# Residual path and query-copy rework in the attention pipeline: folding the two output halves on TensorE, moving the query copy to ScalarE, and shrinking a staging buffer

A Trainium2 kernel in raw Bass, reviewed for correctness before it was run.

## The reference

~~~python
import numpy as np
import jax
import jax.numpy as jnp
def _softmax(x, axis=-1):
    return jax.nn.softmax(x, axis=axis)
def _gelu(x):
    return jax.nn.gelu(x, approximate=True)
def _silu(x):
    return jax.nn.silu(x)
def _sigmoid(x):
    return jax.nn.sigmoid(x)
def _layernorm(x, axis=-1, eps=1e-05):
    m = jnp.mean(x, axis=axis, keepdims=True)
    v = jnp.var(x, axis=axis, keepdims=True)
    return (x - m) / jnp.sqrt(v + eps)
def _scatter_add(tgt, idx, src, axis=0):
    return tgt.at[idx].add(src)
def _segment_sum(src, seg, n):
    return jax.ops.segment_sum(src, seg, n)
kernel_name = 'mk_metaformer_d1_conv_nhwc256_r4_10b186'
def setup_inputs(seed: int=0):
    np.random.seed(seed)
    _w = jnp.asarray
    def _rec_inputs():
        import jax
        import jax.numpy as jnp
        _gk = jax.random.key(seed)
        x = -0.000125 + 0.9999 * jax.random.normal(jax.random.fold_in(_gk, 1), (32, 16, 16, 64), jnp.float32)
        return x
    x = _rec_inputs()
    def _L0_conv_setup():
        import jax, jax.numpy as jnp
        import numpy as np
        from jax import lax
        HEADS, DK, DV, WSZ = (8, 32, 32, 8)
        SCALE = DK ** (-0.5)
        def _conv(t, w):
            return lax.conv_general_dilated(t, w, (1, 1), 'SAME', dimension_numbers=('NHWC', 'HWIO', 'NHWC'))
        key = jax.random.key(seed)
        ks = jax.random.split(key, 8)
        B, H, W, C = (32, 16, 16, 64)
        s1 = 1.0 / np.sqrt(C)
        s3 = 1.0 / np.sqrt(9 * C)
        return {'x': jax.random.normal(ks[0], (B, H, W, C), jnp.float32), 'w_q': jax.random.normal(ks[1], (1, 1, C, DK * HEADS), jnp.float32) * s1, 'w_k': jax.random.normal(ks[2], (1, 1, C, DK * HEADS), jnp.float32) * s1, 'w_v': jax.random.normal(ks[3], (1, 1, C, DV * HEADS), jnp.float32) * s1, 'w_local': jax.random.normal(ks[4], (3, 3, DV * HEADS, DV * HEADS), jnp.float32) * s3, 'b_local': jnp.zeros((DV * HEADS,), jnp.float32), 'w_out': jax.random.normal(ks[5], (1, 1, DV * HEADS, C), jnp.float32) * s1, 'b_out': jnp.zeros((C,), jnp.float32)}
    _L0_conv_all = _L0_conv_setup()
    _L0_conv_in = {k: v for k, v in _L0_conv_all.items() if k in ('w_q', 'w_k', 'w_v', 'w_local', 'b_local', 'w_out', 'b_out')}
    del _L0_conv_all
    def _L0_ffn_setup():
        import jax, jax.numpy as jnp
        import numpy as np
        TOP_K = 2
        key = jax.random.key(seed)
        ks = jax.random.split(key, 4)
        B, L, D, H, E = (8, 1024, 64, 256, 8)
        s = 0.02
        return {'x': jax.random.normal(ks[0], (B, L, D), jnp.float32), 'Wg': jax.random.normal(ks[1], (D, E), jnp.float32) * s, 'bg': jnp.zeros((E,), jnp.float32), 'W1': jax.random.normal(ks[2], (E, D, H), jnp.float32) * s, 'b1': jnp.zeros((E, H), jnp.float32), 'W2': jax.random.normal(ks[3], (E, H, D), jnp.float32) * s, 'b2': jnp.zeros((E, D), jnp.float32)}
    _L0_ffn_all = _L0_ffn_setup()
    _L0_ffn_in = {k: v for k, v in _L0_ffn_all.items() if k in ('Wg', 'bg', 'W1', 'b1', 'W2', 'b2')}
    del _L0_ffn_all
    return {'x': x, 'L0_conv_w_q': _L0_conv_in['w_q'], 'L0_conv_w_k': _L0_conv_in['w_k'], 'L0_conv_w_v': _L0_conv_in['w_v'], 'L0_conv_w_local': _L0_conv_in['w_local'], 'L0_conv_b_local': _L0_conv_in['b_local'], 'L0_conv_w_out': _L0_conv_in['w_out'], 'L0_conv_b_out': _L0_conv_in['b_out'], 'L0_ffn_Wg': _L0_ffn_in['Wg'], 'L0_ffn_bg': _L0_ffn_in['bg'], 'L0_ffn_W1': _L0_ffn_in['W1'], 'L0_ffn_b1': _L0_ffn_in['b1'], 'L0_ffn_W2': _L0_ffn_in['W2'], 'L0_ffn_b2': _L0_ffn_in['b2']}
def reference(x, L0_conv_w_q, L0_conv_w_k, L0_conv_w_v, L0_conv_w_local, L0_conv_b_local, L0_conv_w_out, L0_conv_b_out, L0_ffn_Wg, L0_ffn_bg, L0_ffn_W1, L0_ffn_b1, L0_ffn_W2, L0_ffn_b2):
    import jax
    import jax.numpy as jnp
    def _L0_conv_ref(x, w_q, w_k, w_v, w_local, b_local, w_out, b_out):
        import jax, jax.numpy as jnp
        import numpy as np
        from jax import lax
        HEADS, DK, DV, WSZ = (8, 32, 32, 8)
        SCALE = DK ** (-0.5)
        def _conv(t, w):
            return lax.conv_general_dilated(t, w, (1, 1), 'SAME', dimension_numbers=('NHWC', 'HWIO', 'NHWC'))
        B, H, W, C = x.shape
        nx, ny = (H // WSZ, W // WSZ)
        q = _conv(x, w_q)
        k = _conv(x, w_k)
        v = _conv(x, w_v)
        local_out = _conv(v, w_local) + b_local
        def to_windows(t, d):
            t = t.reshape(B, nx, WSZ, ny, WSZ, HEADS, d)
            return t.transpose(0, 1, 3, 5, 2, 4, 6).reshape(B * nx * ny, HEADS, WSZ * WSZ, d)
        qw, kw, vw = (to_windows(q, DK), to_windows(k, DK), to_windows(v, DV))
        dots = jnp.einsum('bhid,bhjd->bhij', qw, kw) * SCALE
        attn = jax.nn.softmax(dots, axis=-1)
        out = jnp.einsum('bhij,bhjd->bhid', attn, vw)
        out = out.reshape(B, nx, ny, HEADS, WSZ, WSZ, DV)
        out = out.transpose(0, 1, 4, 2, 5, 3, 6).reshape(B, H, W, HEADS * DV)
        out = out + local_out
        out = _conv(out, w_out) + b_out
        return out
    def _L0_ffn_ref(x, Wg, bg, W1, b1, W2, b2):
        import jax, jax.numpy as jnp
        import numpy as np
        TOP_K = 2
        B, L, D = x.shape
        E = W1.shape[0]
        xf = x.reshape(-1, D)
        gate_logits = xf @ Wg + bg
        top_w, top_i = jax.lax.top_k(gate_logits, TOP_K)
        top_w = jax.nn.softmax(top_w, axis=-1)
        w_dense = jnp.sum(jax.nn.one_hot(top_i, E, dtype=xf.dtype) * top_w[..., None], axis=1)
        out = jnp.zeros_like(xf)
        for e in range(E):
            h = jax.nn.gelu(xf @ W1[e] + b1[e], approximate=False)
            out = out + w_dense[:, e:e + 1] * (h @ W2[e] + b2[e])
        return out.reshape(B, L, D)
    def _gn(v, G=32, eps=1e-05):
        B_, H_, W_, C_ = v.shape
        g = v.reshape(B_, H_, W_, G, C_ // G)
        m = jnp.mean(g, axis=(1, 2, 4), keepdims=True)
        s = jnp.var(g, axis=(1, 2, 4), keepdims=True)
        return ((g - m) / jnp.sqrt(s + eps)).reshape(v.shape)
    def _ln_c(v, eps=1e-06):
        m = jnp.mean(v, axis=-1, keepdims=True)
        s = jnp.var(v, axis=-1, keepdims=True)
        return (v - m) / jnp.sqrt(s + eps)
    def _ln_t(v, eps=1e-05):
        m = jnp.mean(v, axis=-1, keepdims=True)
        s = jnp.var(v, axis=-1, keepdims=True)
        return (v - m) / jnp.sqrt(s + eps)
    def _to_tokens(v):
        B_, H_, W_, C_ = v.shape
        return v.reshape(B_, H_ * W_, C_)
    def _from_tokens(t, like):
        return t.reshape(like.shape)
    x = x + _L0_conv_ref(_ln_c(x), L0_conv_w_q, L0_conv_w_k, L0_conv_w_v, L0_conv_w_local, L0_conv_b_local, L0_conv_w_out, L0_conv_b_out)
    t = _to_tokens(x)
    t = t + _L0_ffn_ref(_ln_t(t), L0_ffn_Wg, L0_ffn_bg, L0_ffn_W1, L0_ffn_b1, L0_ffn_W2, L0_ffn_b2)
    x = _from_tokens(t, x)
    return x
_drawn_inputs = setup_inputs
def setup_inputs(seed=0):
    import zlib
    import numpy as np
    out = dict(_drawn_inputs(seed))
    spreads = {'L0_conv_b_local': (0.0, 0.1),
     'L0_conv_b_out': (0.0, 0.34),
     'L0_ffn_bg': (0.0, 0.654),
     'L0_ffn_b1': (0.0, 0.8),
     'L0_ffn_b2': (0.0, 0.492)}
    factors = {'L0_ffn_Wg': 3.725, 'L0_ffn_W1': 8.0, 'L0_ffn_W2': 8.0}
    for name, (base, spread) in spreads.items():
        noise = np.random.default_rng([zlib.crc32(name.encode()), seed]).standard_normal(out[name].shape)
        drawn = base * np.exp(spread * noise) if base else spread * noise
        out[name] = jnp.asarray(drawn.astype(out[name].dtype))
    for name, factor in factors.items():
        out[name] = (out[name] * factor).astype(out[name].dtype)
    return out
~~~

## The kernel before

This version passed the check below.

Parts that the change does not touch are left out, as marked.

~~~python
import itertools
import numpy as np
import concourse.bass as bass
from concourse import mybir
from contextlib import ExitStack
F32 = mybir.dt.float32
F16 = mybir.dt.float16
U32 = mybir.dt.uint32
ACT = mybir.ActivationFunctionType
ALU = mybir.AluOpType
AX = mybir.AxisListType
B, HI, WI, C = 32, 16, 16, 64
HEADS, DK, WSZ = 8, 32, 8
HC = HEADS * DK
E, HID = 8, 256
P = 128
WT = WSZ * WSZ
NT = B * HI * WI // P
TG = 4
NG = NT // TG
GT = TG * P
IG = GT // (HI * WI)
PAIRS = HEADS // 2
TAPS = 9
PADW = WI + 4
PADH = HI + 2
KH = HID // P
BT = 2 * TG
CLS = E * (E - 1) // 2
CAP = NT * P
DYN = NT - 1
BLOCKS = CLS + DYN
NOROW = NT * P
ROW = 2 * C + 4
# ... lines 35 to 37 left out
REC = R_B2 + C // 2
SLOTS = 22
REACH = 6
LANES = 16
GANG = 4
EPS_C, EPS_T = 1e-6, 1e-5
SCALE = DK ** -0.5
XS = 16.0
WS = 16.0
# ... lines 47 to 50 left out
def real(g):
    return 0 <= g < NG
def is_step(g, s):
    return g == s
def tile(g, u):
    return sh(g, u // TG), u % TG
def idx(g, per, extra=0):
    return at(g, per, extra)
def wait(eng, sem, value):
# ... lines 60 to 64 left out
TP = (TAPS + 1) // 2
QT = NT // 4
LOADS = (0, QT // 2, QT, 2 * QT, 3 * QT, NT)
LAST = NG + 3
BATCH = [(2 * b, 2) for b in range(NG // 2)]
NB = len(BATCH)
LATE = NG // 2 - 3
SHARED = NG // 2 - 2
def stats_slot(b):
    return 4 * (BATCH[b][0] + BATCH[b][1] + 1) + 2
STEADY = dict(norm=(1, 2, 3), halves=(4, 5, 6, 7), low=(6, 8), turned=9, xs=10, gate=11, gate_out=11, logits=11, top=(12, 12),
              index=(13, 13), classes=(13, 14), tanh=15, ranks=15, ranks_out=15, weights=16, place=17,
              send=(18, 19, 20, 21, 22, 23, 24, 25))
PLANS = {b: STEADY for b in range(3)}
# ... lines 79 to 92 left out
EARLY = 5
FIRST = TG * (BATCH[EARLY][0] + BATCH[EARLY][1]) - CLS
REST = DYN - FIRST
HEAD = 7
TABLE = FIRST + 5
# ... lines 98 to 103 left out
PAIR_OF = list(itertools.combinations(range(E), 2))
def groups(b):
    return range(BATCH[b][0], BATCH[b][0] + BATCH[b][1])
def tiles_of(b):
    return range(TG * BATCH[b][0], TG * (BATCH[b][0] + BATCH[b][1]))
def program(nc, x, w_qk, w_vh, w_v, w_local, b_local, w_out, b_out, wg, bg, w1, b2, w2b1, cst, cst16, rows_hbm, out):
    ctx = ExitStack()
    with ctx:
        def sb(name, shape, dt=F32):
            return ctx.enter_context(nc.sbuf_tensor(name, shape, dt))
        def sem(name):
            return ctx.enter_context(nc.semaphore(name))
        ident = sb("ident", [P, P])
        ident16 = sb("ident16", [P, P], F16)
        sel16 = sb("sel16", [P, 2, P], F16)
        both16 = sb("both16", [P, 2, C], F16)
        cst_sb = sb("cst_sb", [P, 6, CLS])
        seq16 = sb("seq16", [P, 2, P], F16)
        ones32 = sb("ones32", [P, CLS])
        wqkT = sb("wqkT", [DK, HEADS, 3, C])
        wvTh = sb("wvTh", [DK, HEADS, C])
        wvT = sb("wvT", [P, 2, C])
        wloc = sb("wloc", [P, 2, TAPS, HC])
        wo_sb = sb("wo_sb", [P, 2, C])
        wo_h = sb("wo_h", [DK, HEADS, C])
        vl = sb("vl", [P, TP, HC])
        vlT = sb("vlT", [P, TP, 2, P])
        rows = sb("rows", [3, P])
        cols = sb("cols", [P, 3])
        ybias = sb("ybias", [P, 1])
        bg_sb = sb("bg_sb", [P, E])
        g_hi = sb("g_hi", [P, HEADS * C], F16)
# ... lines 136 to 139 left out
        wg_sb = sb("wg_sb", [P, E])
        wg_hl = sb("wg_hl", [P, 2, E], F16)
        x_sb = sb("x_sb", [P, NT, C])
        rowb = sb("rowb", [P, NT, ROW])
        st = sb("st", [P, NT, 6])
        mean = sb("mean", [P, NT])
        rstd = sb("rstd", [P, NT])
        va = sb("va", [P, NT])
        vb = sb("vb", [P, NT])
        vc = sb("vc", [P, NT])
        xn = sb("xn", [P, 2, TG, C])
        xc = sb("xc", [P, 2, TG, C])
        hl = sb("hl", [P, 2, TG, 2, C], F16)
        xsp = sb("xsp", [P, 3, IG, PADH, PADW], F16)
        bd = sb("bd", [P, 2, TG * 2, 2, WT])
        bt = sb("bt", [P, 2, TG * 2, P])
        aa = sb("aa", [P, 2, PAIRS, GT])
        sc = sb("sc", [P, 2, HEADS, WT])
        pe_ = sb("pe_", [P, 2, HEADS, WT])
        pn = sb("pn", [P, 2, HEADS * WT])
        pt = sb("pt", [P, 2, PAIRS, P])
        mx = sb("mx", [P, 2, HEADS])
        sm = sb("sm", [P, 2, HEADS])
        rs = sb("rs", [P, 2, HEADS])
        zs = sb("zs", [P, 2, TG, PAIRS, P])
        ys = sb("ys", [P, 2, GT])
        cv32 = ys[:].rearrange("p b t -> p (b t)")[0:C, 0:TAPS * C]
        tmp = sb("tmp", [P, 2, TG, C])
        g32 = tmp[:].rearrange("p b t c -> p (b t c)")
        vp = sb("vp", [P, 4, BT])
        vs = sb("vs", [P, 4, BT])
# ... lines 171 to 193 left out
        tcol = sb("tcol", [P, 4])
        tb = sb("tb", [P, 8])
        tbu = sb("tbu", [3, DYN], U32)
        zrow = sb("zrow", [P, ROW])
        lastu = sb("lastu", [1, CLS], U32)
        wl = wloc[:].rearrange("p k t o -> p (k t o)")
        w1s = wl[:, 0:E * HID].rearrange("p (e n) -> p e n", e=E)
        b2s = wl[:, E * HID:E * (HID + C)].rearrange("p (e c) -> p e c", e=E)
        rec16 = wrec[:].bitcast(F16)
        row16 = rowb[:].bitcast(F16)
        x1 = rowb[:, :, C:2 * C]
        def records(flat, first, count):
            return [flat[:, first + k * 2 * REC:first + (k + 1) * 2 * REC].rearrange("p (x r) -> p x r", x=2) for k in range(count)]
        zf = zs[:].rearrange("p b t a c -> p (b t a c)")
        xq = bd[:, :, :, 0]
        xw = bt[:, :, :, 0:C]
        xr = zf[:, 0:SLOTS * ROW].rearrange("p (s r) -> p s r", s=SLOTS)
        xt0 = SLOTS * ROW
        xtt = zf[:, xt0:xt0 + 3 * C].bitcast(F16).rearrange("p (s n) -> p s n", s=3)
        ob = bt[:].rearrange("p b t j -> p (b t j)")[:, 0:LANES * C].rearrange("p (s c) -> p s c", s=LANES)
        af = aa[:].rearrange("p b a t -> p (b a t)")
        hh = af[:, 0:2 * 4 * P].rearrange("p (s q n) -> p s q n", s=2, q=4)
        wcur = (records(x_sb[:].rearrange("p t c -> p (t c)"), 0, 4) + records(wl, 0, 5) + records(af, 2 * 4 * P, 3)
                + records(bd[:].rearrange("p b t k j -> p (b t k j)"), 0, 2)
                + [records(t[:].rearrange("p b h j -> p (b h j)"), 0, 1)[0] for t in (sc, pe_, pt)]
                + records(pn[:].rearrange("p b n -> p (b n)"), 0, 1)
                + records(rowb[:].rearrange("p t r -> p (t r)"), 0, 10))
        RING = len(wcur)
        SENT_FROM = RING - 10
        banks = [ctx.enter_context(nc.psum_tensor(f"bank{i}", [P, 512], F32)) for i in range(8)]
        wqk_in = sem("wqk_in")
# ... lines 225 to 231 left out
        x_in = [sem(f"x_in{i}") for i in range(len(LOADS) - 1)]
        ident_ready = sem("ident_ready")
        g_done = sem("g_done")
        g_halves = sem("g_halves")
# ... lines 236 to 358 left out
        def _(sp):
            def load_x(k):
                tiles = slice(LOADS[k], LOADS[k + 1])
                sp.dma_start(x_sb[:, tiles, :], x_tiles[:, tiles, :]).then_inc(x_in[k], 16)
            load_x(0)
            sp.dma_start(wvTh[:], w_vh).then_inc(wv_in, 16)
# ... lines 365 to 384 left out
            for j in range(BLOCKS):
# ... lines 386 to 402 left out
                start = starts[(d if d is not None and d < FIRST else k if d is None else d - FIRST) % GANG]
                sp.dma_start(xr[:, j % SLOTS], rows_hbm[bass.ds(start, P), :]).then_inc(row_in[j % SLOTS], 16)
        @block.gpsimd
        def _(pool):
            nc.gpsimd.memset(ident[:], 0.0).then_inc(pool_step, 1)
            nc.gpsimd.memset(ones32[:], 1.0).then_inc(ident_ready, 1)
            pool.wait_ge(pool_step, 1)
            nc.gpsimd.affine_select(out=ident[:], in_=ident[:], compare_op=ALU.not_equal, fill=1.0, base=0,
                                    pattern=[[-1, P]], channel_multiplier=1).then_inc(ident_ready, 1)
            pool.wait_ge(ident_ready, 2)
            nc.gpsimd.tensor_copy(ident16[:], ident[:]).then_inc(ident_ready, 1)
            for w in range(2):
                pool.wait_ge(ident_ready, 3 + w)
                nc.gpsimd.tensor_copy(sel16[:, w].rearrange("p (k a c) -> p k a c", k=2, c=WSZ),
                                      ident16[:].rearrange("p (a n c) -> p a n c", n=2, c=WSZ)[:, :, w].unsqueeze(1)
                                      .broadcast_to([P, 2, WSZ, WSZ])).then_inc(ident_ready, 1)
            for k in range(2):
                rows_k = slice(k * C, (k + 1) * C)
                pool.wait_ge(ident_ready, 5 + k)
                nc.gpsimd.tensor_copy(both16[rows_k], ident16[rows_k, rows_k].unsqueeze(1).broadcast_to([C, 2, C])).then_inc(ident_ready, 1)
            pool.wait_ge(ident_ready, 7)
            nc.gpsimd.memset(xsp[:], 0.0).then_inc(zeroed, 1)
            nc.gpsimd.memset(half_pow[:], -0.5).then_inc(rows_set, 1)
            nc.gpsimd.memset(zrow[:, 0:2 * C + 2], 0.0).then_inc(rows_set, 1)
            nc.gpsimd.iota(zrow[:, 2 * C + 2:ROW].bitcast(U32), [[0, 2]], base=NOROW, channel_multiplier=0).then_inc(rows_set, 1)
            nc.gpsimd.iota(rowb[:, :, 2 * C + 2:ROW].bitcast(U32), [[P, NT], [0, 2]], base=0, channel_multiplier=1).then_inc(rows_set, 1)
            def before_normalise(g, u):
                if u == 1:
                    wait(pool, norm_ready, at(g, 1, 0))
                    if is_step(g, 2):
                        pool.wait_ge(rstd_ready, 2)
                    if is_step(g, 4):
                        pool.wait_ge(rstd_ready, 3)
                if u == 2:
                    wait(pool, half_ready, at(g, 2, 1))
                    wait(pool, x16_done, at(g, 1, -1))
                    wait(pool, xswap_done, at(g, 1, -1))
            def normalise(g, u):
                b = g % 2
                def of_tile(a):
                    return a[:, bass.ds(idx(g, TG), TG)].unsqueeze(2).broadcast_to([P, TG, C])
                if u == 1:
                    nc.gpsimd.tensor_tensor(xc[:, b], x_sb[:, bass.ds(idx(g, TG), TG), :], of_tile(mean), ALU.subtract).then_inc(half_ready, 1)
                if u == 2:
                    nc.gpsimd.tensor_tensor(xn[:, b], xc[:, b], of_tile(rstd), ALU.mult).then_inc(xn_ready, 1)
                    nc.gpsimd.tensor_tensor(hl[:, b, :, 0, :], xc[:, b], of_tile(rstd), ALU.mult).then_inc(half_ready, 1)
                if u == 3:
                    wait(pool, xn_ready, at(g, 1, 0))
                    wait(pool, half_ready, at(g, 2, 2))
                    nc.gpsimd.tensor_tensor(hl[:, b, :, 1, :], xn[:, b], hl[:, b, :, 0, :], ALU.subtract).then_inc(norm_ready, 1)
            pool_n = [0]
# ... lines 454 to 456 left out
            def linked():
                pool.wait_ge(ln2_step, pool_n[0])
            def token_norm(b, part):
                n = TG * BATCH[b][1]
# ... lines 461 to 463 left out
                if part == 0:
                    wait(pool, stats2_ready, groups(b)[-1] + 1)
                    if b == 0:
                        pool.wait_ge(rows_set, 4)
                    link(nc.gpsimd.tensor_tensor(a, me, mo, ALU.subtract))
                    link(nc.gpsimd.tensor_tensor(v, qe, qo, ALU.add))
# ... lines 470 to 491 left out
            def power(b):
                n = TG * BATCH[b][1]
                pool.wait_ge(power_in, b - SHARED + 1)
                nc.gpsimd.tensor_tensor(vs[:, 3, 0:n], vs[:, 2, 0:n], half_pow[:, 0:n], ALU.pow).then_inc(power_out, 1)
            def low_half(g):
                tiles = slice(g * TG, (g + 1) * TG)
                wait(pool, high2_ready, g + 1)
                nc.gpsimd.tensor_tensor(row16[:, tiles, C:2 * C], xn2[:, g % 2], row16[:, tiles, 0:C],
                                        ALU.subtract).then_inc(norm2_ready, 1)
            def send(b, k):
                t = tiles_of(b)[k]
                if k == 0:
                    wait(pool, pos_ready, b + 1)
                    wait(pool, weights_ready, b + 1)
                    wait(pool, norm2_ready, groups(b)[-1] + 1)
                    if b == 0:
                        pool.wait_ge(filled, 16)
                nc.gpsimd.indirect_dma_start(out=rows_hbm, out_offset=bass.IndirectOffsetOnAxis(ap=posu[:, t:t + 1], axis=0),
                                             in_=rowb[:, t], in_offset=None, bounds_check=CLS * CAP - 1,
                                             oob_is_err=False).then_inc(sent[int(b > EARLY)], 16)
            def body(g):
                nn = sh(g, 2)
                for u in range(TG):
# ... lines 515 to 525 left out
                    if real(t):
                        if real(nn):
                            before_normalise(nn, u)
                            normalise(nn, u)
                        wait(pool, rs_ready, at(t, TG, v + 1))
                        wait(pool, pt_done, at(t, TG, v - 1))
                        nc.gpsimd.tensor_tensor(pn[:, v % 2, :].rearrange("p (h j) -> p h j", h=HEADS), pe_[:, v % 2],
                                                rs[:, v % 2].unsqueeze(2).broadcast_to([P, HEADS, WT]), ALU.mult).then_inc(pn_ready, 1)
# ... lines 534 to 537 left out
            for j in range(BLOCKS):
                wait(pool, comb_ready, j + 1)
                if full_of(j) is None:
                    k = j - FIRST
                    pool.wait_ge(masked, k + 1)
                    idx_j = oidx[:, k:k + 1]
                else:
# ... lines 545 to 548 left out
            for k in range(LANES):
                pool.wait_ge(stored[k], 16 * len(range(k, BLOCKS, LANES)))
        @block.scalar
        def _(act):
# ... lines 553 to 580 left out
            def second_xs(b):
                n = TG * BATCH[b][1]
                wait(act, xt2_done, b + 1)
                wait(act, gate_done, b)
                nc.scalar.copy(xs2[:, 0:n * P], rt_bank(b)[:].bitcast(F16)[:, 0:n * P]).then_inc(xs2_ready, 1)
            def gate_out(b):
                n = TG * BATCH[b][1]
                wait(act, gate_done, b + 1)
                wait(act, lg_ready, b - 1)
                nc.scalar.copy(gx[:, b % 2, 0:n], gate_words(b).rearrange("p (t k e) -> p t k e", t=n, k=2)).then_inc(gate_out_ready, 1)
            def gate_tanh(b):
                n = TG * BATCH[b][1]
# ... lines 593 to 595 left out
            def ranks_out(b):
                n = TG * BATCH[b][1]
                wait(act, rank_done, b + 1)
                wait(act, pos_ready, b)
                nc.scalar.copy(rk[:, 0:n + 1], rank_words(b).rearrange("p (t k) -> p t k", k=CLS)).then_inc(rank_ready, 1)
            def conv_weights_out(u):
                if u == 0:
                    for j in range(2):
                        act.wait_ge(vl_done, j + 1)
                        nc.scalar.copy(vl[:, 2 * j:2 * j + 2], vlb[j][:].rearrange("p (m o) -> p m o", m=2)).then_inc(vl_ready, 1)
                if u == 1:
                    act.wait_ge(vl_done, 3)
                    nc.scalar.copy(vl[0:C, TP - 1], vlb[2][0:C, 0:HC]).then_inc(vl_ready, 1)
                for j in range(2):
                    if u == j + 1:
                        act.wait_ge(vlT_done, j + 1)
                        nc.scalar.copy(vlT[:, 2 * j:2 * j + 2], vltb[j][:].rearrange("p (m a c) -> p m a c", m=2, a=2)).then_inc(vlT_ready, 1)
                if u == 2:
                    act.wait_ge(vlT_done, 3)
                    nc.scalar.copy(vlT[:, TP - 1, :, 0:C], vltb[2][:, 0:2 * C].rearrange("p (a c) -> p a c", a=2)).then_inc(vlT_ready, 1)
                if u == 3:
                    act.wait_ge(cw_done, 1)
# ... lines 618 to 620 left out
            def keys_out(nxt, pr):
                wait(act, a_done, at(nxt, PAIRS, pr + 1))
                wait(act, dots_done, at(nxt, TG, -TG))
                dst = aa[:, nxt % 2, pr, :].rearrange("p (n ty c) -> p ty n c", n=2, c=WSZ)
                nc.scalar.mul(dst, turn[a_turn[pr]][:].rearrange("p (ty n c) -> p ty n c", n=2, c=WSZ), 1.0 / WS).then_inc(a_ready, 1)
            def values_out(g, u):
                t, v = tile(g, u - 4)
                if real(t):
                    wait(act, z_done, at(t, TG, v + 1))
                    wait(act, att_done, at(t, 1, -1))
                    nc.scalar.copy(zs[:, t % 2, v], zb[:].rearrange("p (a b) -> p a b", a=PAIRS)).then_inc(z_ready, 1)
            def body(g):
                nxt = sh(g, 1)
                for u in range(TG):
# ... lines 635 to 637 left out
                    values_out(g, u)
                    for b, k in due("xs", g, u):
                        if b <= 4:
                            second_xs(b)
# ... lines 642 to 644 left out
                    if u == 1 and real(nxt):
                        wait(act, x16_done, at(nxt, 1, 1))
                        wait(act, conv_done, at(nxt, 1, -2))
                        if is_step(nxt, 0):
                            act.wait_ge(zeroed, 1)
                        src = half(turn[X16])
                        nc.scalar.copy(xsp[:, nxt % 3, :, 1:1 + HI, 2:2 + WI],
                                       src.rearrange("p (m y c) -> p m y c", m=IG, y=HI)).then_inc(xsp_ready, 1)
                    t, v = tile(g, u - 3)
                    if real(t):
                        wait(act, pt_done, at(t, TG, v + 1))
                        wait(act, z_done, at(t, TG, v - 1))
                        nc.scalar.copy(pt[:, v % 2], ptb[:].rearrange("p (a b) -> p a b", a=PAIRS)).then_inc(pt_ready, 1)
                    if u == 1 and real(nxt):
                        for b, k in due("ranks_out", g, u):
                            ranks_out(b)
                    if u == 2 and real(nxt):
                        keys_out(nxt, 0)
                        keys_out(nxt, 1)
                    t, v = tile(g, u)
                    if real(t):
                        wait(act, sub_ready, at(t, TG, v + 1))
                        wait(act, pn_ready, at(t, TG, v - 1))
                        wait(act, sum_ready, at(t, TG, v - 1))
                        nc.scalar.activation(pe_[:, v % 2], sc[:, v % 2], ACT.Exp,
                                             scale=SCALE / XS / XS).then_inc(exp_ready, 1)
                    if is_step(g, 0):
                        conv_weights_out(u)
                    if is_step(g, -1) and u == 3:
                        act.wait_ge(sq_in, 2)
                        nc.scalar.sqrt(vb[:, QT // 2:QT], va[:, QT // 2:QT]).then_inc(sq_done, 1)
                    if is_step(g, 2) and u == 1:
                        act.wait_ge(sq_in, 3)
                        nc.scalar.sqrt(vb[:, QT:], va[:, QT:]).then_inc(sq_done, 1)
                    if is_step(g, 3):
                        if u == 0:
                            act.wait_ge(w1_in, 16 * 3)
                        nc.scalar.mul(rec16[:, 2 * u:2 * u + 2, 0:HID], w1s[:, 2 * u:2 * u + 2], WS).then_inc(w1_high, 1)
                        if u == 3:
                            nc.scalar.copy(rec16[:, :, 2 * R_B2:2 * REC], b2s).then_inc(w1_high, 1)
                    prv = sh(g, -2)
                    if u == 0 and real(prv):
                        wait(act, att_done, at(prv, 1, 1))
                        wait(act, yt_done, at(prv, 1, -1))
                        nc.scalar.activation(ys[:, prv % 2, :], attb[:], ACT.Identity, scale=1.0 / (XS * WS), bias=ybias[:, 0:1]).then_inc(y_ready, 1)
                    if u == 1 and real(g):
                        wait(act, z_done, at(g, TG, -TG))
                        wait(act, xswap_done, at(g, 1, 1))
                        src = turn[XSWAP][:].rearrange("p (n t c) -> p t n c", n=2, t=TG)
                        nc.scalar.copy(xw[:, g % 2].rearrange("p (t n) c -> p t n c", n=2), src).then_inc(xw_ready, 1)
                    for b, k in due("xs", g, u):
                        if b > 4:
# ... lines 697 to 708 left out
            def rows_t(j):
                wait(act, xt3_done, j + 1)
                wait(act, hid_done, 2 * (j - 2))
                nc.scalar.copy(xtt[:, j % 3], half(xtb[j % 2])[:, 0:P]).then_inc(xt3_ready, 1)
            nc.scalar.activation(ybias[:], ybias[:], ACT.Gelu)
            rows_t(0)
# ... lines 715 to 725 left out
        def _(dve):
# ... lines 727 to 758 left out
            def statistics(lo, hi):
                dve.wait_ge(x_in[max(k for k in range(len(x_in)) if LOADS[k] <= lo)], 16)
                for v in range(lo, hi):
                    nc.vector.bn_stats(st[:, v, :], x_sb[:, v, :]).then_inc(stats1_ready, 1)
            statistics(0, QT // 2)
            dve.wait_ge(stats1_ready, QT // 2)
            variance(EPS_C, 0, QT // 2)
            rsqrt(1, 0, QT // 2)
            def normalise(g, src, hb):
                b = g % 2
                for v in range(TG):
# ... lines 770 to 946 left out
            def body(g):
                nxt, prv2, nn = sh(g, 1), sh(g, -2), sh(g, 2)
                if is_step(g, -1):
                    dve.wait_ge(wvo_done, 1)
                    nc.vector.tensor_scalar(wvo[:], banks[0][:, 0:PAIRS * C].rearrange("p (a c) -> p a c", a=PAIRS),
                                            WS, None, ALU.mult).then_inc(wvo_ready, 1)
                if is_step(g, 3):
                    dve.wait_ge(ffn_in, 16 * 4)
                    link(nc.vector.tensor_scalar(wg_sb[:], wg_sb[:], WS, None, ALU.mult))
# ... lines 956 to 958 left out
                for u in range(TG):
                    t, v = tile(g, u)
                    if real(t):
                        src = dots[v % 2][:].rearrange("p (h j) -> p h j", h=HEADS)
                        wait(dve, dots_done, at(t, TG, v + 1))
                        nc.vector.tensor_reduce(mx[:, v % 2], src, axis=AX.X, op=ALU.max).then_inc(mx_ready, 1)
                        wait(dve, mx_ready, at(t, TG, v + 1))
                        wait(dve, exp_ready, at(t, TG, v - 1))
                        nc.vector.tensor_tensor(sc[:, v % 2], src, mx[:, v % 2].unsqueeze(2).broadcast_to([P, HEADS, WT]),
                                                ALU.subtract).then_inc(sub_ready, 1)
                    t, v = tile(g, u - 1)
                    if real(t):
                        wait(dve, exp_ready, at(t, TG, v + 1))
                        nc.vector.reduce_sum(sm[:, v % 2], pe_[:, v % 2], axis=AX.X).then_inc(sum_ready, 1)
                        wait(dve, sum_ready, at(t, TG, v + 1))
                        wait(dve, pn_ready, at(t, TG, v - 1))
                        nc.vector.reciprocal(rs[:, v % 2], sm[:, v % 2]).then_inc(rs_ready, 1)
                    if u == 1 and real(nxt):
                        b = nxt % 2
                        src = turn[XT][:].rearrange("p (t y n c) -> p t y n c", t=TG, y=WSZ, n=2)
                        dst = xq[:, b].rearrange("p (t n) (y c) -> p t y n c", n=2, y=WSZ)
                        wait(dve, xt_done, at(nxt, 1, 1))
                        wait(dve, dots_done, at(nxt, TG, -TG))
                        nc.vector.tensor_copy(dst, src).then_inc(bd_ready, 1)
                    if u == 2 and real(prv2):
                        src = turn[YT][:].rearrange("p (t k c) -> p t k c", t=TG, k=2)
                        b = prv2 % 2
                        wait(dve, yt_done, at(prv2, 1, 1))
                        xs = x_sb[:, bass.ds(idx(prv2, TG), TG), :]
                        xd = x1[:, bass.ds(idx(prv2, TG), TG), :]
                        nc.vector.tensor_tensor(tmp[:, b], src[:, :, 0], xs, ALU.add).then_inc(x1_ready, 1)
                        wait(dve, x1_ready, at(prv2, 2, 1))
                        nc.vector.tensor_tensor(xd, src[:, :, 1], tmp[:, b], ALU.add).then_inc(x1_ready, 1)
                        wait(dve, x1_ready, at(prv2, 2, 2))
                        for v in range(TG):
                            ins = nc.vector.bn_stats(st[:, idx(prv2, TG, v), :], x1[:, idx(prv2, TG, v), :])
                        ins.then_inc(stats2_ready, 1)
                    if is_step(g, 0) and u == 0:
                        link(nc.vector.memset(ybias[:], 0.0))
                        dve.wait_ge(ybias_done, 1)
                        dve.wait_ge(cols_ready, 1)
                        nc.vector.tensor_tensor(ybias[0:C, :], ptb[0:C, 256:257], cols[0:C, 2:3], ALU.add).then_inc(ybias_ready, 1)
                    if is_step(g, -1) and u == 3:
                        dve.wait_ge(cols_done, 1)
                        nc.vector.tensor_copy(cols[:], ptb[:, 0:3]).then_inc(cols_ready, 1)
                    if is_step(g, 0) and u == 3:
                        dve.wait_ge(cw_ready, 2)
                        cvt = cv32.rearrange("p (t c) -> p t c", t=TAPS)
                        nc.vector.tensor_copy(cv[0:C, :, 0, :], cvt).then_inc(cv_ready, 1)
                        dve.wait_ge(cv_ready, 1)
                        nc.vector.tensor_tensor(cv[0:C, :, 1, :], cvt, cv[0:C, :, 0, :], ALU.subtract).then_inc(cv_ready, 1)
                    if is_step(g, 3):
                        dve.wait_ge(w1_high, u + 1)
                        nc.vector.scalar_tensor_tensor(rec16[:, 2 * u:2 * u + 2, HID:2 * HID], w1s[:, 2 * u:2 * u + 2], WS,
# ... lines 1013 to 1111 left out
        def _(pe):
            def early_hold(n):
                for _ in range(n):
                    nc.tensor.matmul(banks[2][:, 0:P], ident[:], ident[:], start=True, stop=True)
            pe.wait_ge(ident_ready, 2)
            early_hold(7)
            pe.wait_ge(wqk_in, 16)
# ... lines 1119 to 1122 left out
            pe.wait_ge(wv_in, 32)
            pe.wait_ge(ident_ready, 7)
            pe.wait_ge(wout_in, 32)
            for h in range(HEADS):
# ... lines 1127 to 1182 left out
            def second_xt(b, g):
                wait(pe, norm2_ready, groups(b)[-1] + 1)
                if b < LATE:
                    if real(sh(g, -2)):
                        wait(pe, x1_ready, at(sh(g, -2), 2, 2))
                else:
                    wait(pe, xw_ready, NG)
# ... lines 1190 to 1193 left out
            def gate_logits(b, g, u):
                n = TG * BATCH[b][1]
                wait(pe, xs2_ready, b + 1)
                if b < LATE and real(sh(g, -2)):
                    wait(pe, x1_ready, at(sh(g, -2), 2, 2 if u == 3 else 0))
                if b == 0:
                    pe.wait_ge(gatew_ready, 2)
                for v in range(n):
                    last = nc.tensor.matmul(gate_words(b)[:, v * 2 * E:(v + 1) * 2 * E], xs2[:, v * P:(v + 1) * P],
                                            wg_hl[:].rearrange("p k e -> p (k e)"), start=True, stop=True)
                last.then_inc(gate_done, 1)
            def ranks(b, g):
# ... lines 1206 to 1209 left out
                if b == 0:
                    pe.wait_ge(cst_in, 32)
                out_ = rank_words(b)
                src = oh[:].rearrange("p t k -> p (t k)")
                nc.tensor.matmul(out_, seq16[:, 0], src[:, 0:(n + 1) * CLS], start=True, stop=False)
                for d in range(1, n + 1):
                    last = nc.tensor.matmul(out_[:, d * CLS:], seq16[:, 1], src[:, 0:(n + 1 - d) * CLS], start=False, stop=(d == n))
                last.then_inc(rank_done, 1)
            def scores_and_values(g, u):
                t, v = tile(g, u)
                tz, vz = tile(g, u - 4)
                if real(t):
                    if v == 0:
                        wait(pe, a_ready, at(t, PAIRS, PAIRS))
                        wait(pe, bd_ready, at(t, 1, 1))
                    wait(pe, sub_ready, at(t, TG, v - 1))
                if real(tz):
                    wait(pe, pt_ready, at(tz, TG, vz + 1))
                    wait(pe, xw_ready, at(tz, 1, 1))
                    wait(pe, z_ready, at(tz, TG, vz))
                zo = zb[:].rearrange("p (a y n c) -> p a y n c", a=PAIRS, y=WSZ, n=2)
                for w in range(2):
                    j0 = (w * TG + v) * WT
                    for k in range(2):
                        same, other = slice(k * C, (k + 1) * C), slice((1 - k) * C, (2 - k) * C)
                        if real(t):
                            scored = nc.tensor.matmul(dots[v % 2][same, w * 2 * P:(w + 1) * 2 * P], xq[same, t % 2, 2 * v + w],
                                                      aa[same, t % 2, :, j0:j0 + WT], start=True, stop=True)
                        if real(tz):
                            valued = nc.tensor.matmul(zo[other, :, :, w, :], xw[same, tz % 2, 2 * vz + w],
                                                      pt[same, vz % 2, 2 * w:2 * w + 2], start=True, stop=True)
                if real(t):
                    scored.then_inc(dots_done, 1)
                if real(tz):
                    valued.then_inc(z_done, 1)
            def taps(prv, lo, hi):
                if lo == 0:
                    wait(pe, y_ready, at(prv, 1, 0))
                    if is_step(prv, 0):
                        pe.wait_ge(cv_in, 16)
                for k in range(lo, hi):
# ... lines 1251 to 1273 left out
            def body(g):
                nxt, prv, prv2 = sh(g, 1), sh(g, -1), sh(g, -2)
                for u in range(TG):
# ... lines 1277 to 1293 left out
                    if u == 1:
# ... lines 1295 to 1305 left out
                        if real(nxt):
                            wait(pe, xsp_ready, at(nxt, 1, 1))
                            if real(sh(g, -3)):
                                wait(pe, x1_ready, at(sh(g, -3), 2, 2))
                            window_read(g)
                            nc.tensor.matmul(turn[XT][:], both16[:].rearrange("p k c -> p (k c)"), xsp[:, nxt % 3, :, 1:1 + HI, 2:2 + WI],
                                             start=True, stop=True).then_inc(xt_done, 1)
                        for b, k in due("ranks", g, u):
                            if b < 4:
                                wait(pe, xsp_ready, at(nxt, 1, 1))
                                ranks(b, g)
                    if u == 2:
                        if real(nxt):
                            if is_step(nxt, 0):
                                pe.wait_ge(g_ready, 1)
                            wait(pe, xsp_ready, at(nxt, 1, 1))
                            wait(pe, xw_ready, at(nxt, 1, 0))
                            do_a(nxt, 0)
                            for b, k in due("ranks", g, 1):
                                wait(pe, rank_ready, b + 1)
                            do_a(nxt, 1)
                        if real(prv2):
                            if real(nxt):
                                wait(pe, bd_ready, at(nxt, 1, 1))
                            else:
                                wait(pe, bd_ready, NG)
                                wait(pe, x1_ready, at(prv2, 2, 0))
                            window_read(g)
                            wait(pe, y_ready, at(prv2, 1, 1))
                            for k in range(TG):
                                last = nc.tensor.transpose(turn[YT][:, k * P:(k + 1) * P], ys[:, prv2 % 2, k * P:(k + 1) * P], ident[:])
                            last.then_inc(yt_done, 1)
                            if is_step(prv2, NG - 1):
                                pe.wait_ge(sub_ready, NT)
                                pe.wait_ge(w1_ready, TG)
                                hold(8)
                    if u in (2, 3) and real(prv):
                        taps(prv, 3 * u - 3, 3 * u)
                    if is_step(g, -1) and u == 3:
                        pe.wait_ge(rows_in, 16 * 3)
                        nc.tensor.transpose(ptb[:, 0:3], rows[:], ident[0:3, 0:3]).then_inc(cols_done, 1)
                    if is_step(g, 0):
                        if u == 0:
                            pe.wait_ge(cols_ready, 1)
                            for k in range(2):
                                last = nc.tensor.matmul(ptb[0:C, 256:257], wo_sb[:, k], cols[:, k:k + 1],
# ... lines 1352 to 1358 left out
                    for b, k in due("gate", g, u):
                        if b >= LATE:
                            gate_logits(b, g, u)
                        if b == SHARED:
                            hold(4)
                            pe.wait_ge(tb_ready, 1)
                            nc.tensor.transpose(banks[5][0:3, 0:FIRST], tb[0:FIRST, 0:3], ident[0:FIRST, 0:FIRST]).then_inc(tb_done, 1)
                            hold(24)
                        if b == SHARED + 1:
# ... lines 1368 to 1415 left out
_INS = ['L0_conv_w_local', 'L0_conv_b_local', 'L0_conv_w_out',
        'L0_conv_b_out', 'L0_ffn_Wg', 'L0_ffn_bg', 'L0_ffn_W1']
def kernel(**inputs):
# ... lines 1419 to 1441 left out
    for name, a in laid.items():
        a = np.ascontiguousarray(a)
        arrays[f"in_{name}"] = a
        args.append(nc.dram_tensor(f"in_{name}", a.shape, mybir.dt.from_np(a.dtype), kind="ExternalInput").ap())
    args.append(nc.dram_tensor("rows_hbm", ((CLS + 1) * CAP, ROW), F32, kind="Internal").ap())
    args.append(nc.dram_tensor("out", (B * HI * WI, C), F32, kind="ExternalOutput").ap())
# ... lines 1448 to 1451 left out
~~~

## The change

The change takes work off VectorE in the mixer steps. The two channel halves of `ys` are transposed and summed in one fp32 matmul against a stacked pair of identities, `halves32`, so the residual needs one VectorE add instead of two. The copy of the transposed queries from PSUM into `xq` moves from VectorE at `u == 1` to ScalarE at `u == 2`. `bt` drops its unused half, and the waits are extended where orderings used to come from VectorE.

~~~diff
--- before.py
+++ after.py
@@ -116,8 +116,9 @@
         ident = sb("ident", [P, P])
         ident16 = sb("ident16", [P, P], F16)
         sel16 = sb("sel16", [P, 2, P], F16)
         both16 = sb("both16", [P, 2, C], F16)
+        halves32 = sb("halves32", [P, C])
         cst_sb = sb("cst_sb", [P, 6, CLS])
         seq16 = sb("seq16", [P, 2, P], F16)
         ones32 = sb("ones32", [P, CLS])
         wqkT = sb("wqkT", [DK, HEADS, 3, C])
@@ -151,9 +152,9 @@
         xc = sb("xc", [P, 2, TG, C])
         hl = sb("hl", [P, 2, TG, 2, C], F16)
         xsp = sb("xsp", [P, 3, IG, PADH, PADW], F16)
         bd = sb("bd", [P, 2, TG * 2, 2, WT])
-        bt = sb("bt", [P, 2, TG * 2, P])
+        bt = sb("bt", [P, 2, TG * 2, C])
         aa = sb("aa", [P, 2, PAIRS, GT])
         sc = sb("sc", [P, 2, HEADS, WT])
         pe_ = sb("pe_", [P, 2, HEADS, WT])
         pn = sb("pn", [P, 2, HEADS * WT])
@@ -205,9 +206,9 @@
         def records(flat, first, count):
             return [flat[:, first + k * 2 * REC:first + (k + 1) * 2 * REC].rearrange("p (x r) -> p x r", x=2) for k in range(count)]
         zf = zs[:].rearrange("p b t a c -> p (b t a c)")
         xq = bd[:, :, :, 0]
-        xw = bt[:, :, :, 0:C]
+        xw = bt[:]
         xr = zf[:, 0:SLOTS * ROW].rearrange("p (s r) -> p s r", s=SLOTS)
         xt0 = SLOTS * ROW
         xtt = zf[:, xt0:xt0 + 3 * C].bitcast(F16).rearrange("p (s n) -> p s n", s=3)
         ob = bt[:].rearrange("p b t j -> p (b t j)")[:, 0:LANES * C].rearrange("p (s c) -> p s c", s=LANES)
@@ -419,9 +420,13 @@
             for k in range(2):
                 rows_k = slice(k * C, (k + 1) * C)
                 pool.wait_ge(ident_ready, 5 + k)
                 nc.gpsimd.tensor_copy(both16[rows_k], ident16[rows_k, rows_k].unsqueeze(1).broadcast_to([C, 2, C])).then_inc(ident_ready, 1)
-            pool.wait_ge(ident_ready, 7)
+            for k in range(2):
+                rows_k = slice(k * C, (k + 1) * C)
+                pool.wait_ge(ident_ready, 7 + k)
+                nc.gpsimd.tensor_copy(halves32[rows_k], ident[rows_k, rows_k]).then_inc(ident_ready, 1)
+            pool.wait_ge(ident_ready, 9)
             nc.gpsimd.memset(xsp[:], 0.0).then_inc(zeroed, 1)
             nc.gpsimd.memset(half_pow[:], -0.5).then_inc(rows_set, 1)
             nc.gpsimd.memset(zrow[:, 0:2 * C + 2], 0.0).then_inc(rows_set, 1)
             nc.gpsimd.iota(zrow[:, 2 * C + 2:ROW].bitcast(U32), [[0, 2]], base=NOROW, channel_multiplier=0).then_inc(rows_set, 1)
@@ -658,8 +663,12 @@
                     if u == 1 and real(nxt):
                         for b, k in due("ranks_out", g, u):
                             ranks_out(b)
                     if u == 2 and real(nxt):
+                        wait(act, xt_done, at(nxt, 1, 1))
+                        wait(act, dots_done, at(nxt, TG, -TG))
+                        nc.scalar.copy(xq[:, nxt % 2].rearrange("p (t n) (y c) -> p t y n c", n=2, y=WSZ),
+                                       turn[XT][:].rearrange("p (t y n c) -> p t y n c", t=TG, y=WSZ, n=2)).then_inc(bd_ready, 1)
                         keys_out(nxt, 0)
                         keys_out(nxt, 1)
                     t, v = tile(g, u)
                     if real(t):
@@ -972,24 +981,12 @@
                         nc.vector.reduce_sum(sm[:, v % 2], pe_[:, v % 2], axis=AX.X).then_inc(sum_ready, 1)
                         wait(dve, sum_ready, at(t, TG, v + 1))
                         wait(dve, pn_ready, at(t, TG, v - 1))
                         nc.vector.reciprocal(rs[:, v % 2], sm[:, v % 2]).then_inc(rs_ready, 1)
-                    if u == 1 and real(nxt):
-                        b = nxt % 2
-                        src = turn[XT][:].rearrange("p (t y n c) -> p t y n c", t=TG, y=WSZ, n=2)
-                        dst = xq[:, b].rearrange("p (t n) (y c) -> p t y n c", n=2, y=WSZ)
-                        wait(dve, xt_done, at(nxt, 1, 1))
-                        wait(dve, dots_done, at(nxt, TG, -TG))
-                        nc.vector.tensor_copy(dst, src).then_inc(bd_ready, 1)
                     if u == 2 and real(prv2):
-                        src = turn[YT][:].rearrange("p (t k c) -> p t k c", t=TG, k=2)
-                        b = prv2 % 2
                         wait(dve, yt_done, at(prv2, 1, 1))
-                        xs = x_sb[:, bass.ds(idx(prv2, TG), TG), :]
-                        xd = x1[:, bass.ds(idx(prv2, TG), TG), :]
-                        nc.vector.tensor_tensor(tmp[:, b], src[:, :, 0], xs, ALU.add).then_inc(x1_ready, 1)
-                        wait(dve, x1_ready, at(prv2, 2, 1))
-                        nc.vector.tensor_tensor(xd, src[:, :, 1], tmp[:, b], ALU.add).then_inc(x1_ready, 1)
+                        nc.vector.tensor_tensor(x1[:, bass.ds(idx(prv2, TG), TG), :], turn[YT][:, 0:TG * C].rearrange("p (t c) -> p t c", t=TG),
+                                                x_sb[:, bass.ds(idx(prv2, TG), TG), :], ALU.add).then_inc(x1_ready, 2)
                         wait(dve, x1_ready, at(prv2, 2, 2))
                         for v in range(TG):
                             ins = nc.vector.bn_stats(st[:, idx(prv2, TG, v), :], x1[:, idx(prv2, TG, v), :])
                         ins.then_inc(stats2_ready, 1)
@@ -1221,8 +1218,10 @@
                 if real(t):
                     if v == 0:
                         wait(pe, a_ready, at(t, PAIRS, PAIRS))
                         wait(pe, bd_ready, at(t, 1, 1))
+                        if is_step(t, 0):
+                            pe.wait_ge(wvo_ready, 1)
                     wait(pe, sub_ready, at(t, TG, v - 1))
                 if real(tz):
                     wait(pe, pt_ready, at(tz, TG, vz + 1))
                     wait(pe, xw_ready, at(tz, 1, 1))
@@ -1331,10 +1330,13 @@
                                 wait(pe, bd_ready, NG)
                                 wait(pe, x1_ready, at(prv2, 2, 0))
                             window_read(g)
                             wait(pe, y_ready, at(prv2, 1, 1))
+                            if is_step(prv2, 0):
+                                pe.wait_ge(ident_ready, 9)
                             for k in range(TG):
-                                last = nc.tensor.transpose(turn[YT][:, k * P:(k + 1) * P], ys[:, prv2 % 2, k * P:(k + 1) * P], ident[:])
+                                last = nc.tensor.matmul(turn[YT][:, k * C:(k + 1) * C], ys[:, prv2 % 2, k * P:(k + 1) * P], halves32[:],
+                                                        start=True, stop=True)
                             last.then_inc(yt_done, 1)
                             if is_step(prv2, NG - 1):
                                 pe.wait_ge(sub_ready, NT)
                                 pe.wait_ge(w1_ready, TG)
~~~

## The check

The check is the build for the chip, then a run in the instruction-level simulator with its race detector on. The run must end, and the outputs must be finite and agree with the reference within bounds. The ways it can end:

A. it passes
B. a data race: two accesses to the same memory (SBUF, PSUM or DRAM) that nothing orders, a PSUM bank conflict among them
C. a semaphore race: a wait that different increments can meet, or an increment or clear that is not ordered with a wait and can change what the wait sees
D. deadlock or hang: instructions wait on each other for ever, whether the build finds the cycle, the simulator stops, or the run times out
E. NaN or inf turns up in an output or on the way
F. wrong values: finite, but they differ from the reference by more than the check allows
G. a read of memory that was never written or still holds another tile's data, or an access out of bounds
H. the build refuses the kernel: no space, an operand or instruction that the hardware rules do not allow, or a check of the builder such as low-precision accumulation
I. the chip stops the program with an error

## The review, before the run

**PSUM bank shared by XT and YT.** PE writes `turn[XT]` at `u == 1`. ScalarE now reads it at `u == 2` and increments `bd_ready`. PE overwrites it with YT only after `wait(pe, bd_ready, at(nxt, 1, 1))`, VectorE reads YT, and the next XT waits on `x1_ready` of `sh(g, -3)`. At steps -1, 0 and 1 there is no YT between two XTs. There the scores at `u == 0` wait for `bd_ready` of that group, and they should precede the XT at `u == 1` (the call site is not shown). This looks closed.

**Orderings that VectorE's `bd_ready` used to carry.** The old increment also told PE that VectorE had read `banks[0]` for `wvo`. The added `pe.wait_ge(wvo_ready, 1)` at `is_step(t, 0)` replaces that. Later reuse of the dots banks is held by `sub_ready`. `cols`, `cv`, `gatew_ready` and `g_ready` have their own semaphores in the lines shown. Hidden setup lines could still lean on the old edge, so a small race risk stays.

**Waits that VectorE lost.** It no longer waits on `xt_done` or on `dots_done` for the previous group. Its visible writes are guarded separately: `sc` by `exp_ready` and `rs` by `pn_ready`. `tmp` is no longer written here.

**Deadlock.** ScalarE's new waits are `xt_done` and `dots_done`. `keys_out(nxt, 0)`, directly after, already waited for the same `dots_done` and for `a_done`, which PE raises after XT. One new edge is PE's YT waiting for ScalarE to reach `u == 2`. ScalarE's earlier waits in that slot are on PE work that precedes YT: `z_done`, `att_done` and `pt_done`. No cycle found.

**`xq` reuse.** Group `nxt` reuses the buffer of `nxt - 2`. `at(nxt, TG, -TG)` requires every score matmul through group `nxt - 2` to be done. Safe.

**Counts.** One add per group does `then_inc(x1_ready, 2)`, so the value goes from 2g to 2g+2. Every visible wait uses extra 0 or 2, and the single odd wait is removed. `ident_ready` ends at 9. The two copies wait for 7 and 8, the `xsp` memset for 9, and PE for 9 before the first use of `halves32`. Older waits for 2 and 7 are still met by the same increments.

**`bt` and `ob`.** `bt` now has 2·8·64 = 1024 words per partition, and `ob` needs 16·64 = 1024, so it fits exactly. `ob` now overlaps both `xw` buffers, not only buffer 0. FFN rows land in the `zs` area, so FFN output should come only after the last attention reads, and PE has finished with `xw` by then.

**Layout and numerics.** `halves32[p, c]` is 1 where p mod 64 equals c, so the product is `ys[c, i] + ys[64+c, i]`, the same sum as before. All operands are fp32 and only the association changes. Four single-matmul groups in one bank have disjoint columns, and none accumulates across matmuls, so clearing the written bits is harmless.

**Least trusted place: instruction forms on the moved copy.** The destination `"p (t n) (y c) -> p t y n c"` has strides 256, 8, 128, 1 over sizes 4, 8, 2, 8. No two dimensions merge, so it needs four free dimensions. VectorE's `tensor_copy` took that form, while every visible ScalarE operand needs at most three. The Trainium skill's SBUF page describes operands with a 4-D tensor layout, which favours acceptance, but its VectorE scalar-operand page shows that some instructions carry 3-D patterns. The increment of 2 is also new: the skill's overview says compute semaphores increment by 1. Neither can be closed from the visible lines, and both would show at the build.

Chances: A 59%, B 9%, C 2%, D 4%, E 1%, F 3%, G 1%, H 20%, I 1%.

Forecast: A

## The result

The version passed the check.

## An earlier try

An earlier version of this change failed with a data race:

~~~text
PsumBankConflict: PSUM bank conflict (core 0): PE WRITE(bank0) and the earlier DVE READ(bank0) both use PSUM bank 0, partitions 0-31, and nothing orders them: the earlier instruction is DVE instruction #29 and engine PE is only synchronized with DVE instructions through #28. Two engines may not access one 2048-byte PSUM bank within the same 32-partition quadrant at the same time, reads included and whether or not their bytes overlap (here partitions 0-127 on DVE and 0-63 on PE): the bank is one single-ported RAM per partition and the hardware does not arbitrate. On trn2 the NEFF runs to completion and NRT reports TRAINIUM_NC_ERROR_TYPE_PSUM_COLLISION (NRT_EXEC_COMPLETED_WITH_ERR, code 1004), a colliding read can return corrupted data and a colliding Activation or DVE write is mostly dropped; measured for every pairing of a PE write, an Activation read or write and a DVE read or write in one block, clean across quadrants and across banks. Order the two with a semaphore wait, or put them on different banks. (neuron-cc's scheduler fences such pairs, in a pass concourse does not run; Tile serializes the accesses to each PSUM bank.)
[cut]
~~~

From that version to this one:

~~~diff
--- before.py
+++ after.py
@@ -147,19 +147,19 @@
         rstd = sb("rstd", [P, NT])
         va = sb("va", [P, NT])
         vb = sb("vb", [P, NT])
         vc = sb("vc", [P, NT])
         xn = sb("xn", [P, 2, TG, C])
         xc = sb("xc", [P, 2, TG, C])
         hl = sb("hl", [P, 2, TG, 2, C], F16)
         xsp = sb("xsp", [P, 3, IG, PADH, PADW], F16)
         bd = sb("bd", [P, 2, TG * 2, 2, WT])
-        bt = sb("bt", [P, 2, TG * 2, P])
+        bt = sb("bt", [P, 2, TG * 2, C])
         aa = sb("aa", [P, 2, PAIRS, GT])
         sc = sb("sc", [P, 2, HEADS, WT])
         pe_ = sb("pe_", [P, 2, HEADS, WT])
         pn = sb("pn", [P, 2, HEADS * WT])
         pt = sb("pt", [P, 2, PAIRS, P])
         mx = sb("mx", [P, 2, HEADS])
         sm = sb("sm", [P, 2, HEADS])
         rs = sb("rs", [P, 2, HEADS])
         zs = sb("zs", [P, 2, TG, PAIRS, P])
@@ -201,19 +201,19 @@
         w1s = wl[:, 0:E * HID].rearrange("p (e n) -> p e n", e=E)
         b2s = wl[:, E * HID:E * (HID + C)].rearrange("p (e c) -> p e c", e=E)
         rec16 = wrec[:].bitcast(F16)
         row16 = rowb[:].bitcast(F16)
         x1 = rowb[:, :, C:2 * C]
         def records(flat, first, count):
             return [flat[:, first + k * 2 * REC:first + (k + 1) * 2 * REC].rearrange("p (x r) -> p x r", x=2) for k in range(count)]
         zf = zs[:].rearrange("p b t a c -> p (b t a c)")
         xq = bd[:, :, :, 0]
-        xw = bt[:, :, :, 0:C]
+        xw = bt[:]
         xr = zf[:, 0:SLOTS * ROW].rearrange("p (s r) -> p s r", s=SLOTS)
         xt0 = SLOTS * ROW
         xtt = zf[:, xt0:xt0 + 3 * C].bitcast(F16).rearrange("p (s n) -> p s n", s=3)
         ob = bt[:].rearrange("p b t j -> p (b t j)")[:, 0:LANES * C].rearrange("p (s c) -> p s c", s=LANES)
         af = aa[:].rearrange("p b a t -> p (b a t)")
         hh = af[:, 0:2 * 4 * P].rearrange("p (s q n) -> p s q n", s=2, q=4)
         wcur = (records(x_sb[:].rearrange("p t c -> p (t c)"), 0, 4) + records(wl, 0, 5) + records(af, 2 * 4 * P, 3)
                 + records(bd[:].rearrange("p b t k j -> p (b t k j)"), 0, 2)
                 + [records(t[:].rearrange("p b h j -> p (b h j)"), 0, 1)[0] for t in (sc, pe_, pt)]
@@ -1213,18 +1213,20 @@
                     last = nc.tensor.matmul(out_[:, d * CLS:], seq16[:, 1], src[:, 0:(n + 1 - d) * CLS], start=False, stop=(d == n))
                 last.then_inc(rank_done, 1)
             def scores_and_values(g, u):
                 t, v = tile(g, u)
                 tz, vz = tile(g, u - 4)
                 if real(t):
                     if v == 0:
                         wait(pe, a_ready, at(t, PAIRS, PAIRS))
                         wait(pe, bd_ready, at(t, 1, 1))
+                        if is_step(t, 0):
+                            pe.wait_ge(wvo_ready, 1)
                     wait(pe, sub_ready, at(t, TG, v - 1))
                 if real(tz):
                     wait(pe, pt_ready, at(tz, TG, vz + 1))
                     wait(pe, xw_ready, at(tz, 1, 1))
                     wait(pe, z_ready, at(tz, TG, vz))
                 zo = zb[:].rearrange("p (a y n c) -> p a y n c", a=PAIRS, y=WSZ, n=2)
                 for w in range(2):
                     j0 = (w * TG + v) * WT
                     for k in range(2):
~~~

## Which parts matter

Each of these was run through the same check:

- the change without its part at lines 209 to 423 (from `xw = bt[:, :, :, 0:C]`) of the kernel before: deadlocked ("DeadlockException: Deadlock detected! / simulate(): machine quiescent with 36 timeline(s) still parked — deadlock: /   core 0 I-2218: parked on SemWait { wait: SyncWait { sync_type: semaphore, id: 144, ant_name: Some("a_done"), wait_mode: sem_ge_imm, wait_value: Some(15), wait_reg: None }, receive_overhead_ns: 4 }")
- the change without its part at lines 976 to 991 (from `if u == 1 and real(nxt):`) of the kernel before: failed with a data race ("PsumBankConflict: PSUM bank conflict (core 0): Activation READ(bank5) and the earlier DVE READ(bank5) both use PSUM bank 5, partitions 0-31, and nothing orders them: the earlier instruction is DVE instruction #38 and engine Activation is only synchronized with DVE instructions through #27. Two engines may not access one 2048-byte PSUM bank within the same 32-partition quadrant at the same time, reads included and whether or not their bytes overlap (here partitions 0-127 on DVE and 0-127 on Activation): the bank is one single-ported RAM per partition and ")
- the change without its part at lines 1225 to 1336 (from `wait(pe, sub_ready, at(t, TG, v - 1))`) of the kernel before: failed with a data race ("PsumBankConflict: PSUM bank conflict (core 0): PE WRITE(bank0) and the earlier DVE READ(bank0) both use PSUM bank 0, partitions 0-31, and nothing orders them: the earlier instruction is DVE instruction #29 and engine PE is only synchronized with DVE instructions through #28. Two engines may not access one 2048-byte PSUM bank within the same 32-partition quadrant at the same time, reads included and whether or not their bytes overlap (here partitions 0-127 on DVE and 0-63 on PE): the bank is one single-ported RAM per partition and the hardware does not ar")

## Why

**Bank 0, where the earlier try broke.** VectorE reads `banks[0]` when it scales `wvo` at `is_step(g, -1)`. In the kernel before, the same VectorE queue later copied the queries and raised `bd_ready`. PE's `wait(pe, bd_ready, at(t, 1, 1))` ahead of the scores therefore also covered the `wvo` read. Moving the copy to ScalarE moves that increment to another engine, and the cover is gone.

The earlier try shows the result: a PE write to bank 0 on partitions 0-63 against VectorE instruction #29, with PE synchronized only through #28. Partitions 0-63 fit a score matmul into `dots[v % 2][same, ...]` with `k` equal to 0, though the mapping of `dots` to banks is left out.

The cure is `if is_step(t, 0): pe.wait_ge(wvo_ready, 1)`. The earlier try lacked this wait and the smaller `bt`. The run without lines 1225 to 1336 lacked this wait and the PE side of the fold. Both give the same conflict, and the wait is the only part missing from both.

**The XT bank.** ScalarE reads `turn[XT]` after `wait(act, xt_done, at(nxt, 1, 1))`. Before writing XT, PE waits for `x1_ready` of `sh(g, -3)`, so VectorE has finished the earlier YT. Before writing YT, PE waits for `bd_ready`, so ScalarE has finished XT. That the two views share a bank is read from these waits, since their definitions are left out.

The run that keeps the old VectorE lines conflicts on bank 5 between a ScalarE read and a VectorE read. This fits the query copy, which that run does on both engines, though the bank behind `turn[XT]` is left out. A copied-but-not-removed read of a PSUM bank that nothing orders with the new one on another engine is a fault even though neither writes the bank.

**`halves32` and `ident_ready`.** GpSimd raises `ident_ready` from 7 to 9 with the two copies, and PE waits for 9 before the first fold. Without lines 209 to 423 there are no copies, and the count visible in the code stops at 7. The `xw` line in that part changes nothing, since `bt` already ends in `C`.

The printed wait is `a_done` at 15, a semaphore that `keys_out` on ScalarE waits for. If `at` is a product plus an offset, 15 is group 3, pair index 2. In PE's code at `u == 2`, `do_a(nxt, 0)` and `do_a(nxt, 1)` come first, then the `ident_ready` wait, placed in step 2 by `is_step(prv2, 0)`. The later `do_a` calls are left out; the printed wait fits their coming after it. So ScalarE waits for PE, and PE waits for an increment nobody makes. The tool prints only the `a_done` waiter; the PE half is reasoned from the code.

**`x1_ready`.** One add with `then_inc(x1_ready, 2)` replaces two of 1, so the group totals stay 2, 4, 6. The odd wait left with the old lines. An increment of 1 would leave `at(prv2, 2, 2)` unmet; not run.

**Values.** `halves32` holds a 64 by 64 identity on each partition half, so the matmul gives `ys[c, i] + ys[64+c, i]`, and VectorE adds `x_sb`. Reading the old interleaved columns, or filling only one half, would break the sum. No run shows either: the run that keeps the old VectorE lines also keeps the old columns, but it stopped on the bank 5 conflict.

**`bt` and `ob`.** The smaller `bt` has 2·8·64 = 1024 words, exactly the 16·64 that `ob` slices.

**Not settled.** No run isolates the fold's arithmetic or the smaller `bt`; each part-removed run stopped earlier on something else. The hidden reuse of `bt` as `ob`, and other edges that leaned on VectorE, are covered only by the full pass.

## On a chip

The build and the simulator accepted a compute increment of 2 on `x1_ready`. The pass leaves open whether the chip carries it out the same way, since the Trainium skill's overview gives 1 as the step for compute semaphores. It also leaves open whether ScalarE on the chip handles the copy's destination with four free dimensions as the simulator does. The first doubt rests on that page, the second only on the code; no chip run is shown.

## The review in hindsight

The forecast of A was right. The deciding step was: "The old increment also told PE that VectorE had read `banks[0]` for `wvo`. The added `pe.wait_ge(wvo_ready, 1)` at `is_step(t, 0)` replaces that." The earlier try and the run without lines 1225 to 1336 support the first half of that statement, and the pass supports the second.

The handover of the XT bank was also traced in the right order, through `bd_ready` and `x1_ready`, and the `ident_ready` count of 9 was closed by counting increments.

One flaw is real but small. The heading "PSUM bank shared by XT and YT" states as fact what only the waits suggest, since the bank assignments are left out. The doubt over the four-dimensional ScalarE copy and the increment of 2 was fair to raise; the build accepted both.

## What to carry to other kernels

When an instruction moves to another engine, list everything its semaphore implied about the old engine's earlier instructions. Each PSUM read that another engine was ordered with only through that semaphore needs a new ordering, such as the wait that bank 0 got here. Remove the old instruction as well, because two engines that merely read one PSUM bank in the same partitions conflict when nothing orders them. When a wait is raised to a new count, check that every increment towards that count is in the program.
